# A change to a kernel

A Trainium2 kernel in raw Bass. Each change is traced through the code before it is run; then its result is given, and at the end why.

## The inputs

The reference program's inputs, by name, type and shape:

~~~text
L0_attn_hidden_states: float32 [2, 512, 256]
L0_attn_in_proj_w: float32 [256, 1344]
L0_attn_conv_w: float32 [768, 4]
L0_attn_conv_b: float32 [768]
L0_attn_A_log: float32 [64]
L0_attn_D: float32 [64]
L0_attn_dt_bias: float32 [64]
L0_attn_norm_w: float32 [512]
L0_attn_out_proj_w: float32 [512, 256]
L0_ffn_A: float32 [8, 64, 256]
L0_ffn_Bw: float32 [8, 256, 64]
L0_ffn_Wg: float32 [8, 256]
L1_attn_w_q: float32 [256, 2048]
L1_attn_b_q: float32 [2048]
L1_attn_w_down: float32 [256, 64]
L1_attn_b_down: float32 [64]
L1_attn_w_up: float32 [64, 1024]
L1_attn_b_up: float32 [1024]
L1_attn_w_o: float32 [2048, 256]
L1_attn_b_o: float32 [256]
L1_attn_qn_w: float32 [128]
L1_attn_kn_w: float32 [128]
L1_attn_gate_w: float32 [16, 128, 128]
L1_attn_gate_b: float32 [16, 128]
L1_ffn_router_w: float32 [32, 256]
L1_ffn_e_bias: float32 [32]
L1_ffn_W_gate: float32 [32, 256, 128]
L1_ffn_W_up: float32 [32, 256, 128]
L1_ffn_W_down: float32 [32, 128, 256]
L1_ffn_shared_gate: float32 [256, 256]
L1_ffn_shared_up: float32 [256, 256]
L1_ffn_shared_down: float32 [256, 256]
~~~

## The kernel

This version passes the check below. Parts that the changes do not touch are left out, as marked.

~~~python
from contextlib import ExitStack
import numpy as np
import concourse.bass as bass
from concourse import mybir
F32 = mybir.dt.float32
U32 = mybir.dt.uint32
ALU = mybir.AluOpType
ACT = mybir.ActivationFunctionType
AX = mybir.AxisListType
P = 128
BATCH, SEQ, DM = 2, 512, 256
NT = BATCH * SEQ
TILES = NT // P
HALVES = NT // 512
KD = DM // P
TPH = TILES // HALVES
INTER, HEADS, PDIM, NSTATE, KCONV = 512, 64, 8, 128, 4
# ... lines 18 to 20 left out
Q = 32
# ... lines 22 to 26 left out
AH, HD, NKV, LATENT = 16, 128, 4, 64
KVG = AH // NKV
QKH = AH + NKV
SEL_TOPK, SEL_DIM = 64, 64
SOFTCAP = 30.0
SLOPE = [2.0 ** (-8.0 * (h + 1) / AH) for h in range(AH)]
KEY_COL = [0, 512, 1024, 896]
NCOL = 1280
VW = HD + 1
LATER, TAKEN, FAR = -1e30, -3e38, -1e30
NE, NG, TKG, TOPK, MSCALE = 32, 8, 3, 4, 2.5
CAP = -(-5 * NT // (4 * NE))
SLOTS = NE * CAP
ST = SLOTS // P
EG = 8
EI = 128
LN_EPS = 1e-5
SEMAPHORES = 256
class Signal:
    def __init__(self, ctx, nc, name):
        self.sem = ctx.enter_context(nc.semaphore(name))
        self.n = 0
    def by(self, ins):
        ins.then_inc(self.sem, 1)
        self.n += 1
    def then_wait(self, eng, ins):
        self.by(ins)
        eng.wait_ge(self.sem, self.n)
def spread(ap, axis, n):
    a = ap.unsqueeze(axis)
    shape = list(a.shape)
    shape[axis] = n
# ... lines 59 to 64 stand in the diff
    return dram.rearrange("(k p) n -> p k n", p=P)
def transpose_rows(pe, nc, m, bank, ready, done):
    for h in range(HALVES):
        for k in range(KD):
            for j in range(TPH):
# ... lines 70 to 80 left out
def project_and_convolve(nc, m, a):
    with ExitStack() as ctx:
        sig = lambda name: Signal(ctx, nc, "proj_" + name)
        sb = lambda name, shape: ctx.enter_context(nc.sbuf_tensor("proj_" + name, shape, F32))
# ... lines 85 to 109 left out
        with nc.Block() as block:
            @block.sync
            def _(sp):
                sp.dma_start(m.ident[:, :], a["c_ident"]).then_inc(x_in.sem, 16)
                for h in range(HALVES):
                    sp.dma_start(m.x[:, TPH * h:TPH * (h + 1), :],
                                 rows(a["x"])[:, TPH * h:TPH * (h + 1), :]).then_inc(x_in.sem, 16)
# ... lines 117 to 131 left out
            def _(pool):
# ... lines 133 to 140 left out
                pool.dma_start(m.d_row[:, :], a["L0_attn_D"].partition_broadcast(P)).then_inc(m.const_in.sem, 16)
# ... lines 142 to 174 left out
            def _(sc):
# ... lines 176 to 198 left out
                for n, ct in enumerate(order):
# ... lines 200 to 202 left out
                    nc.scalar.activation(lin[:, n % 2, :], acc[:, n % 2, :], ACT.Identity, scale=0.5,
                                         bias=hb[:, ct:ct + 1])
                    lin_th.by(nc.scalar.activation(th[:, n % 2, :], acc[:, n % 2, :], ACT.Tanh, scale=0.5,
                                                   bias=hb[:, ct:ct + 1]))
# ... lines 207 to 255 left out
def within_chunks(nc, m, a):
    with ExitStack() as ctx:
        sig = lambda name: Signal(ctx, nc, "chunk_" + name)
        sb = lambda name, shape: ctx.enter_context(nc.sbuf_tensor("chunk_" + name, shape, F32))
# ... lines 260 to 272 left out
        with nc.Block() as block:
# ... lines 274 to 319 left out
            def _(sc):
# ... lines 321 to 327 left out
                def intra_out(i):
                    sc.wait_ge(intra_ps.sem, i + 1)
                    src = m.ps[0:Q, 4:8, :].rearrange("t b (h g d) -> t b h g d", g=G, d=PDIM)
                    for g in range(G):
                        dst = m.xc[Q * g:Q * (g + 1), 0:4, P * i:P * (i + 1)]
# ... lines 333 to 383 left out
def carry_states(nc, m, a):
    with ExitStack() as ctx:
        sig = lambda name: Signal(ctx, nc, "state_" + name)
        sb = lambda name, shape: ctx.enter_context(nc.sbuf_tensor("state_" + name, shape, F32))
# ... lines 388 to 393 left out
        sq = sb("sq", [P, INTER])
        ss = sb("ss", [P, TILES])
# ... lines 396 to 407 left out
        dve, pl, wn, mv_ready, rs_ready, resid = (sig(n) for n in ("dve3", "pool3", "wn", "mv_ready", "rs_ready",
                                                                  "resid"))
        tiles = [i // 2 + TPH * (i % 2) for i in range(TILES)]
        with nc.Block() as block:
# ... lines 412 to 467 left out
            def _(sc):
                for n, i in enumerate(tiles):
                    sc.wait_ge(z_ps.sem, n + 1)
                    if n >= 2:
                        sc.wait_ge(gt_ps.sem, n - 1)
                    th_ready.by(nc.scalar.activation(th[:, n % 2, :], m.ps[:, 5, :], ACT.Tanh, scale=0.125))
                    sc.wait_ge(y2.sem, n + 1)
                    ss_ready.by(nc.scalar.activation(sq[:, :], y[:, n % 2, :, :].rearrange("p h d -> p (h d)"),
                                                     ACT.Square, accum_out=ss[:, n:n + 1]))
                    sc.wait_ge(gt_ps.sem, n + 1)
                    gt_sb.by(nc.scalar.copy(gt[:, n % 2, :], m.ps[:, 6, :]))
            @block.vector
            def _(v):
# ... lines 481 to 494 left out
                def normalise(n):
                    i = tiles[n]
                    v.wait_ge(rs_ready.sem, n + 1)
                    v.wait_ge(mv_ready.sem, n + 1)
                    resid.by(nc.vector.tensor_scalar(m.x[:, i, :], r[:, n % 2, :], mv[:, n % 2, 0:1],
                                                     rs[:, n % 2, 0:1], ALU.subtract, ALU.mult))
# ... lines 501 to 586 left out
def lora_experts(nc, m, a):
    with ExitStack() as ctx:
        sig = lambda name: Signal(ctx, nc, "lora_" + name)
        sb = lambda name, shape: ctx.enter_context(nc.sbuf_tensor("lora_" + name, shape, F32))
# ... lines 591 to 603 left out
        hT_ps, hT_sb, y_ps, dve, pl = (sig(n) for n in ("hT_ps", "hT_sb", "y_ps", "dve4", "pool4"))
        mv_ready, rs_ready, x_ready = sig("mv_ready"), sig("rs_ready"), sig("x_ready")
        NJ = LE * LR // P
        with nc.Block() as block:
# ... lines 608 to 676 left out
            def _(v):
# ... lines 678 to 680 left out
                dve.then_wait(v, nc.vector.tensor_reduce(mx[:, :], lps, AX.X, ALU.max))
                ex_in.then_wait(v, nc.vector.tensor_tensor(lg[:, :, :], lps, spread(mx[:, :], 2, LE), ALU.subtract))
                dve.then_wait(v, nc.vector.tensor_scalar(hot[:, :, :], lg[:, :, :], 0.0, None, ALU.is_equal))
                dve.then_wait(v, nc.vector.tensor_tensor(hot[:, :, :], hot[:, :, :], spread(m.first8[:, :], 1, TILES),
                                                         ALU.mult))
                dve.then_wait(v, nc.vector.tensor_reduce(mx[:, :], hot[:, :, :], AX.X, ALU.max))
                dve.then_wait(v, nc.vector.tensor_tensor(hot[:, :, :], hot[:, :, :], spread(mx[:, :], 2, LE),
                                                         ALU.is_equal))
                v.wait_ge(ex_out.sem, 1)
                dve.then_wait(v, nc.vector.tensor_reduce(sm[:, :], ex[:, :, :], AX.X, ALU.add))
# ... lines 691 to 693 left out
                def tail(i):
# ... lines 695 to 697 left out
                    dve.then_wait(v, nc.vector.tensor_tensor(work.r[:, i % 2, :], m.ps[:, 3 + 4 * (i % 2), 0:DM],
# ... lines 699 to 715 left out
            def _(pool):
                for i in range(TILES):
                    ln_scale(nc, pool, m, work, i, pl, mv_ready, rs_ready)
def load_qkv(nc, m, a, sp):
    sp.dma_start(m.w_down[:, :, :], k_tiles(a["L1_attn_w_down"])).then_inc(m.qkv_in.sem, 16)
    sp.dma_start(m.b_down[:, :], a["L1_attn_b_down"].unsqueeze(1), allow_slow_non_contiguous=True
                 ).then_inc(m.qkv_in.sem, 16)
    sp.dma_start(m.w_up[:, :], a["L1_attn_w_up"]).then_inc(m.qkv_in.sem, 16)
    sp.dma_start(m.b_up[:, :], a["L1_attn_b_up"].partition_broadcast(P)).then_inc(m.qkv_in.sem, 16)
# ... lines 725 to 735 stand in the diff
        latT = sb("latT", [LATENT, NT])
        cw = sb("cw", [P, 2, TPH, HD])
# ... lines 738 to 753 stand in the diff
                load_qkv(nc, m, a, sp)
            @block.tensor
            def _(pe):
                pe.wait_ge(m.qkv_in.sem, 16 * QKV_LOADS)
                transpose_rows(pe, nc, m, 0, lambda i: None, xt_ps)
                pe.wait_ge(xt_sb.sem, 4)
                for h in range(HALVES):
                    for k in range(KD):
                        last = nc.tensor.matmul(m.ps[0:LATENT, 4 + h, :], m.w_down[:, k, :],
# ... lines 763 to 837 stand in the diff
                    v_ready.by(nc.vector.tensor_tensor(m.v[:, i, :, 0:HD],
# ... lines 839 to 969 stand in the diff
        yT_ps, yT_sb, g_ps, g_sb, z_ready, gb_ready, dve = (sig(n) for n in (
            "yT_ps", "yT_sb", "g_ps", "g_sb", "z_ready", "gb_ready", "dve7"))
        todo = [(b, h) for b in range(BATCH) for h in range(AH)]
# ... lines 973 to 978 stand in the diff
                def scores(n):
                    b, h = todo[n]
# ... lines 981 to 1000 left out
                def turn(n):
                    pe.wait_ge(y_sb.sem, n + 1)
                    if n >= 1:
                        pe.wait_ge(yT_sb.sem, n)
                    for j in range(TPH):
                        last = nc.tensor.transpose(m.ps[:, 5, P * j:P * (j + 1)], yn[:, n % 2, j, :], m.ident[:, :])
                    yT_ps.by(last)
# ... lines 1008 to 1025 left out
            def _(sc):
                def cap(n):
                    sc.wait_ge(s_ps.sem, n + 1)
# ... lines 1029 to 1032 left out
                def gating(n):
# ... lines 1034 to 1038 left out
                    g_sb.by(nc.scalar.activation(tg[:, n % 2, :], m.ps[:, 6, :], ACT.Tanh,
                                                 bias=gb[:, todo[n][1]:todo[n][1] + 1]))
                sc.wait_ge(gb_ready.sem, 1)
                cap(0)
                for n in range(N):
                    sc.wait_ge(biased.sem, n + 1)
# ... lines 1045 to 1052 left out
            def normalise(v, n):
                v.wait_ge(y_ps.sem, n + 1)
                if n >= 2:
                    v.wait_ge(yT_ps.sem, n - 1)
                y3 = m.ps[:, 3, 0:3 * VW].rearrange("p (j d) -> p j d", d=VW)
                nc.vector.reciprocal(rd[:, n % 2, 0:3], y3[:, :, HD])
                dve.then_wait(v, nc.vector.reciprocal(rd[:, n % 2, 3:4], m.ps[:, 4, HD:HD + 1]))
                nc.vector.scalar_tensor_tensor(yn[:, n % 2, 0:3, :], y3[:, :, 0:HD], 0.5,
                                               spread(rd[:, n % 2, 0:3], 2, HD), ALU.mult, ALU.mult)
                y_sb.by(nc.vector.tensor_scalar(yn[:, n % 2, 3, :], m.ps[:, 4, 0:HD], rd[:, n % 2, 3:4], 0.5,
                                                ALU.mult, ALU.mult))
            @block.vector
            def _(v):
                v.wait_ge(m.attn_in.sem, 16 * ATTN_LOADS)
                gb_ready.by(nc.vector.tensor_scalar(gb[:, :], m.gate_b[:, :], 0.5, None, ALU.mult))
                def finish(n):
                    b, h = todo[n]
                    v.wait_ge(g_sb.sem, n + 1)
                    z_ready.by(nc.vector.scalar_tensor_tensor(m.qT[:, h, SEQ * b:SEQ * (b + 1)], tg[:, n % 2, :], 1.0,
                                                              yT[:, n % 2, :], ALU.add, ALU.mult))
# ... lines 1073 to 1079 stand in the diff
                    if n >= 1:
                        normalise(v, n - 1)
                normalise(v, N - 1)
                finish(N - 2)
                finish(N - 1)
def attention_output(nc, m, a):
    with ExitStack() as ctx:
        sig = lambda name: Signal(ctx, nc, "out_" + name)
        sb = lambda name, shape: ctx.enter_context(nc.sbuf_tensor("out_" + name, shape, F32))
        work = ln_work(sb)
# ... lines 1090 to 1097 stand in the diff
                    for h in range(AH):
                        last = nc.tensor.matmul(m.ps[:, i % 2, 0:DM], m.qT[:, h, P * i:P * (i + 1)], m.w_o[:, h, :],
                                                start=h == 0, stop=h == AH - 1)
# ... lines 1101 to 1107 stand in the diff
                    v.wait_ge(xb.sem, i + 1)
                    if i >= 2:
                        v.wait_ge(x_ready.sem, i - 1)
                    dve.then_wait(v, nc.vector.tensor_tensor(work.r[:, i % 2, :], m.ps[:, i % 2, 0:DM], m.x[:, i, :],
                                                             ALU.add))
                    ln_stats(nc, v, work, i, dve, mv_ready)
                    ln_apply(nc, v, m, work, i, i, rs_ready, x_ready)
            @block.gpsimd
            def _(pool):
                for i in range(TILES):
                    ln_scale(nc, pool, m, work, i, pl, mv_ready, rs_ready)
def load_up_down(nc, m, a, sp):
    for h in range(2):
        e = slice(16 * h, 16 * h + 16)
        for k in range(KD):
            sp.dma_start(m.w_up_e[:, e, k, :], a["L1_ffn_W_up"][e, P * k:P * (k + 1), :].rearrange("e p i -> p e i")
                         ).then_inc(m.up_in.sem, 16)
    for h in range(2):
        e = slice(16 * h, 16 * h + 16)
        sp.dma_start(m.w_down_e[:, e, :], a["L1_ffn_W_down"][e, :, :].rearrange("e i d -> i e d")
                     ).then_inc(m.down_in.sem, 16)
def load_gate(nc, m, a, sp):
    for k in range(KD):
        sp.dma_start(m.w_gate_e[:, :, k, :], a["L1_ffn_W_gate"][:, P * k:P * (k + 1), :].rearrange("e p i -> p e i")
                     ).then_inc(m.gate_in.sem, 16)
# ... lines 1133 to 1139 stand in the diff
        before = sb("before", [P, P])
        every = sb("every", [P, P])
        lower = sb("lower", [P, NG, NG])
# ... lines 1143 to 1149 left out
        top = sb("top", [P, TILES, 8])
# ... lines 1151 to 1159 left out
        sw = sb("sw", [P, ST, NE])
# ... lines 1161 to 1166 left out
        with nc.Block() as block:
            @block.sync
            def _(sp):
                sp.dma_start(rw[:, :], a["L1_ffn_router_w"]).then_inc(c_in.sem, 16)
                sp.dma_start(eb[:, :], a["L1_ffn_e_bias"].partition_broadcast(P)).then_inc(c_in.sem, 16)
                sp.dma_start(before[:, :], a["c_before"]).then_inc(c_in.sem, 16)
                sp.dma_start(lower[:, :, :], a["c_lower"]).then_inc(c_in.sem, 16)
# ... lines 1174 to 1181 stand in the diff
                transpose_rows(pe, nc, m, 0, lambda i: None, xt_ps)
                for k in range(KD):
                    last = nc.tensor.transpose(m.ps[:, 4, NE * k:NE * (k + 1)], rw[:, P * k:P * (k + 1)],
                                               m.ident[0:NE, 0:NE])
# ... lines 1186 to 1215 left out
                pe.wait_ge(m.gate_in.sem, 16 * KD)
                pe.wait_ge(m.up_in.sem, 16 * 2 * KD)
                def down(g):
                    pe.wait_ge(h_ready.sem, g + 1)
                    if g == 0:
                        pe.wait_ge(m.down_in.sem, 32)
# ... lines 1222 to 1266 left out
            def _(pool):
                nc.gpsimd.memset(restart[:, :, 1:], 1.0)
                nc.gpsimd.memset(restart[:, :, 0:1], 0.0)
                ready.by(nc.gpsimd.memset(every[:, :], 1.0))
            @block.vector
            def _(v):
# ... lines 1273 to 1319 left out
                info_ready.then_wait(v, stt(info[:, :, 1:], mk[:, :, :], MSCALE, spread(cnt[:, :], 2, NE), ALU.mult,
# ... lines 1321 to 1339 left out
                    v.wait_ge(gu_ps.sem, 2 * g + 2)
                    h_ready.by(tt(hT[:, EG * CAP * g:EG * CAP * (g + 1)], sg[:, g % 2, :],
                                  m.ps[:, 2 * (g % 2) + 1, 0:EG * CAP], ALU.mult))
# ... lines 1343 to 1349 stand in the diff
        back = sb("back", [P, ST, NT])
        y = sb("y", [P, ST, DM])
        sg = sb("sg", [P, 2, 512])
        hs = sb("hs", [P, KD, NT])
# ... lines 1354 to 1357 left out
        mv_ready, rs_ready, x_ready, dve, pl = (sig(n) for n in ("mv_ready", "rs_ready", "x_ready", "dve10", "pool10"))
        with nc.Block() as block:
            @block.sync
            def _(sp):
                for n, name in enumerate(("gate", "up", "down")):
                    sp.dma_start(w_row[:, n, :, :], k_tiles(a["L1_ffn_shared_" + name])).then_inc(c_in.sem, 16)
                sp.dma_start(token[:, :], a["c_iota"]).then_inc(c_in.sem, 16)
                for i in range(TILES):
                    sp.wait_ge(x_ready.sem, i + 1)
                    sp.dma_start(rows(out)[:, i, :], m.x[:, i, :]).then_inc(m.stored.sem, 16)
                sp.wait_ge(m.stored.sem, 16 * TILES)
            @block.tensor
            def _(pe):
# ... lines 1371 to 1386 left out
                pe.wait_ge(y_sb.sem, ST // 2)
# ... lines 1388 to 1396 left out
                pe.wait_ge(back_ready.sem, ST)
                for i in range(TILES):
# ... lines 1399 to 1402 left out
                    dst = m.ps[:, 4 + i % 2, 0:DM]
# ... lines 1404 to 1423 left out
            def _(v):
# ... lines 1425 to 1435 left out
                for i in range(TILES):
# ... lines 1437 to 1439 left out
                    dve.then_wait(v, nc.vector.tensor_tensor(work.r[:, i % 2, :], m.ps[:, 4 + i % 2, 0:DM],
# ... lines 1441 to 1444 left out
            def _(pool):
                for i in range(TILES):
                    ln_scale(nc, pool, m, work, i, pl, mv_ready, rs_ready)
def constants():
# ... lines 1449 to 1472 left out
    dist = np.zeros((P, NCOL))
# ... lines 1474 to 1479 left out
def build(nc, a, out, upto=99):
    ctx = ExitStack()
    with ctx:
        m = Memory()
        sb = lambda name, shape, dt=F32: ctx.enter_context(nc.sbuf_tensor(name, shape, dt))
        m.ps = ctx.enter_context(nc.psum_tensor("ps", [P, 8, 512], F32))
        m.x = sb("x", [P, TILES, DM])
        m.xT = sb("xT", [P, KD, NT])
        m.ident = sb("ident", [P, P])
# ... lines 1489 to 1496 stand in the diff
            m.b_down = sba("b_down", [LATENT, 1])
            m.b_o = sba("b_o", [P, DM])
            m.gate_b = sba("gate_b", [P, AH])
            m.w_q = sba("w_q", [P, KD, AH * HD])
            first_layer(nc, m, a, upto)
# ... lines 1502 to 1509 stand in the diff
                m.b_up = sbo("b_up", [P, 2 * NKV * HD])
                m.b_q = sbo("b_q", [P, AH * HD])
# ... lines 1512 to 1538 stand in the diff
            m.lw_a = sbl("lw_a", [P, LE * LR // P, DM])
            m.lw_b = sbl("lw_b", [P, KD, LE, LR])
            m.lw_g = sbl("lw_g", [LE, DM])
# ... lines 1542 to 1573 left out
def store(nc, m, out):
    with ExitStack() as ctx:
        stored = Signal(ctx, nc, "stored")
        with nc.Block() as block:
            @block.sync
            def _(sp):
                sp.dma_start(rows(out), m.x[:, :, :]).then_inc(stored.sem, 16)
                sp.wait_ge(stored.sem, 16)
# ... lines 1582 to 1595 left out
~~~

## The check

Each version is built for the chip and then run in the instruction-level simulator with its race detector on. The run must end, and the outputs must be finite and agree with the reference within bounds. A version can fail by a data race, a semaphore race, a deadlock, NaN or inf, wrong values, a read of memory that it has not written, or a refusal by the build. The simulator fills memory that was never written with NaN and refuses most reads of bytes that still belong to an earlier tile.

## Change 1, to the kernel above

~~~diff
--- before.py
+++ after.py
@@ -59,6 +59,19 @@
     return a.broadcast_to(shape)
 class Memory:
     pass
+class Space:
+    def __init__(self, ap):
+        self.ap, self.at = ap, 0
+    def take(self, parts, *shape):
+        n = int(np.prod(shape))
+        assert self.at + n <= self.ap.shape[1], (self.at, n)
+        piece = self.ap[0:parts, self.at:self.at + n]
+        self.at += n
+        names = "abcd"[:len(shape)]
+        if len(shape) > 1:
+            piece = piece.rearrange(f"p ({' '.join(names)}) -> p {' '.join(names)}",
+                                    **{k: v for k, v in zip(names[1:], shape[1:])})
+        return piece
 def rows(dram):
     return dram.rearrange("(i p) d -> p i d", p=P)
 def k_tiles(dram):
@@ -725,11 +738,12 @@
     sp.dma_start(m.b_q[:, :], a["L1_attn_b_q"].partition_broadcast(P)).then_inc(m.qkv_in.sem, 16)
     for k, name in enumerate(("L1_attn_qn_w", "L1_attn_kn_w")):
         sp.dma_start(m.norm_qk[:, k, :], a[name].partition_broadcast(P)).then_inc(m.qkv_in.sem, 16)
+    sp.dma_start(m.dist, a["c_dist"]).then_inc(m.qkv_in.sem, 16)
     sp.dma_start(m.cos_row[:, :, :], a["c_cos"]).then_inc(m.qkv_in.sem, 16)
     sp.dma_start(m.sin_row[:, :, :], a["c_sin"]).then_inc(m.qkv_in.sem, 16)
     sp.dma_start(m.w_q[:, :, :], k_tiles(a["L1_attn_w_q"])).then_inc(m.qkv_in.sem, 16)
-QKV_LOADS = 10
-def make_qkv(nc, m, a):
+QKV_LOADS = 11
+def prepare_attention(nc, m, a):
     with ExitStack() as ctx:
         sig = lambda name: Signal(ctx, nc, "qkv_" + name)
         sb = lambda name, shape: ctx.enter_context(nc.sbuf_tensor("qkv_" + name, shape, F32))
@@ -738,16 +752,21 @@
         sw = sb("sw", [P, 2, TPH, HD])
         qb = sb("qb", [P, 2, QKH, HD])
         t1 = sb("t1", [P, QKH, HD])
-        t2 = sb("t2", [P, QKH, HD])
+        sq = m.cos_row
         ss = sb("ss5", [P, 2, QKH])
         half20 = sb("half20", [P, QKH])
+        s = sb("s", [P, 2, SEQ])
+        top = sb("top", [P, 8])
         xt_ps, xt_sb, lat_ps, lat_sb, tab = (sig(n) for n in ("xt_ps", "xt_sb", "lat_ps", "lat_sb", "tab"))
-        q_ps, kv_ps, qb_ready, v_ready, sq_ready = (sig(n) for n in ("q_ps", "kv_ps", "qb_ready", "v_ready",
-                                                                    "sq_ready"))
-        sum_ready, rs_ready, cos_ready, sin_ready = (sig(n) for n in ("sum_ready", "rs_ready", "cos_ready",
-                                                                     "sin_ready"))
-        rot, normed, turned, qk_sb, pl, ones = (sig(n) for n in ("rot", "normed", "turned", "qk_sb", "pool5", "ones"))
+        q_ps, kv_ps, qb_ready, v_ready, squared = (sig(n) for n in ("q_ps", "kv_ps", "qb_ready", "v_ready",
+                                                                   "squared"))
+        rs_ready, cos_ready, sin_ready, rot, normed = (sig(n) for n in ("rs_ready", "cos_ready", "sin_ready", "rot",
+                                                                       "normed"))
+        turned, qk_sb, pl, ones = (sig(n) for n in ("turned", "qk_sb", "pool5", "ones"))
+        s_ps, s_sb, causal, dropped, kept, s_turned, biased, dve = (sig(n) for n in (
+            "s_ps", "s_sb", "causal", "dropped", "kept", "s_turned", "biased", "dve6"))
         NG = QKH // 4
+        LAST = TILES + 3
         with nc.Block() as block:
             @block.sync
             def _(sp):
@@ -763,75 +782,105 @@
                                                 m.xT[:, k, 512 * h:512 * (h + 1)], start=k == 0, stop=k == KD - 1)
                     lat_ps.by(last)
                 pe.wait_ge(lat_sb.sem, 2)
-                def turn(i):
-                    pe.wait_ge(normed.sem, i + 1)
-                    for g in range(NG):
-                        n = NG * i + g
-                        if n >= 2:
-                            pe.wait_ge(qk_sb.sem, n - 1)
-                        for j in range(4):
-                            last = nc.tensor.transpose(m.ps[:, 6 + n % 2, P * j:P * (j + 1)],
-                                                       qb[:, i % 2, 4 * g + j, :], m.ident[:, :])
-                        turned.by(last)
-                for i in range(TILES):
+                def project(i):
+                    t = slice(P * i, P * (i + 1))
                     if i >= 1:
                         pe.wait_ge(qb_ready.sem, 2 * i)
                         pe.wait_ge(v_ready.sem, i)
-                    t = slice(P * i, P * (i + 1))
+                    for c in range(2):
+                        last = nc.tensor.matmul(m.ps[:, 4 + c, :], latT[:, t], m.w_up[:, 512 * c:512 * (c + 1)],
+                                                start=True, stop=True)
+                    kv_ps.by(last)
                     for c in range(4):
                         for k in range(KD):
                             last = nc.tensor.matmul(m.ps[:, c, :], m.xT[:, k, t], m.w_q[:, k, 512 * c:512 * (c + 1)],
                                                     start=k == 0, stop=k == KD - 1)
-                    q_ps.by(last)
-                    for c in range(2):
-                        last = nc.tensor.matmul(m.ps[:, 4 + c, :], latT[:, t], m.w_up[:, 512 * c:512 * (c + 1)],
-                                                start=True, stop=True)
-                    kv_ps.by(last)
+                        if c == 3:
+                            q_ps.by(last)
+                        if i >= 1:
+                            turn(i - 1, c)
                     if i >= 1:
-                        turn(i - 1)
-                turn(TILES - 1)
+                        turn(i - 1, 4)
+                def turn(i, g):
+                    if g == 0:
+                        pe.wait_ge(normed.sem, i + 1)
+                    n = NG * i + g
+                    if n >= 1:
+                        pe.wait_ge(qk_sb.sem, n)
+                    for j in range(4):
+                        last = nc.tensor.transpose(m.ps[:, 6, P * j:P * (j + 1)], qb[:, i % 2, 4 * g + j, :],
+                                                   m.ident[:, :])
+                    turned.by(last)
+                def select_scores(i):
+                    b, j = i // TPH, i % TPH
+                    pe.wait_ge(qk_sb.sem, NG * (i + 1))
+                    if i >= 2:
+                        pe.wait_ge(biased.sem, i - 1)
+                    s_ps.by(nc.tensor.matmul(m.ps[:, 7, 0:P * (j + 1)], m.qT[0:SEL_DIM, 0, P * i:P * (i + 1)],
+                                             m.kT[0:SEL_DIM, 0, SEQ * b:SEQ * b + P * (j + 1)], start=True, stop=True))
+                def select_turn(i):
+                    pe.wait_ge(kept.sem, i + 1)
+                    if i + 1 < TILES:
+                        pe.wait_ge(s_sb.sem, i + 2)
+                    for k in range(i % TPH + 1):
+                        last = nc.tensor.transpose(m.ps[:, 7, P * k:P * (k + 1)], s[:, i % 2, P * k:P * (k + 1)],
+                                                   m.ident[:, :])
+                    s_turned.by(last)
+                for i in range(LAST):
+                    if 2 <= i < TILES + 2:
+                        select_scores(i - 2)
+                    if i < TILES:
+                        project(i)
+                    elif i == TILES:
+                        for g in range(NG):
+                            turn(TILES - 1, g)
+                    if i >= 3:
+                        select_turn(i - 3)
             @block.scalar
             def _(sc):
                 for h in range(HALVES):
                     sc.wait_ge(lat_ps.sem, h + 1)
                     lat_sb.by(nc.scalar.activation(latT[:, 512 * h:512 * (h + 1)], m.ps[0:LATENT, 4 + h, :],
                                                    ACT.Identity, bias=m.b_down[:, 0:1]))
-                def copy_turned(i):
-                    for g in range(NG):
-                        n = NG * i + g
-                        sc.wait_ge(turned.sem, n + 1)
-                        dst = (m.qT[:, 4 * g:4 * g + 4, P * i:P * (i + 1)] if g < 4
-                               else m.kT[:, :, P * i:P * (i + 1)])
-                        qk_sb.by(nc.scalar.copy(dst, m.ps[:, 6 + n % 2, :].rearrange("p (j t) -> p j t", t=P)))
-                for i in range(TILES):
-                    sc.wait_ge(qb_ready.sem, 2 * i + 2)
-                    if i >= 1:
-                        sc.wait_ge(rot.sem, i)
-                    sq_ready.by(nc.scalar.activation(t1[:, :, :], qb[:, i % 2, :, :], ACT.Square))
-                    if i >= 1:
-                        copy_turned(i - 1)
-                copy_turned(TILES - 1)
+                def copy_turned(i, g):
+                    sc.wait_ge(turned.sem, NG * i + g + 1)
+                    dst = (m.qT[:, 4 * g:4 * g + 4, P * i:P * (i + 1)] if g < 4 else m.kT[:, :, P * i:P * (i + 1)])
+                    qk_sb.by(nc.scalar.copy(dst, m.ps[:, 6, :].rearrange("p (j t) -> p j t", t=P)))
+                for i in range(LAST):
+                    if 2 <= i < TILES + 2:
+                        w = P * ((i - 2) % TPH + 1)
+                        sc.wait_ge(s_ps.sem, i - 1)
+                        if i >= 4:
+                            sc.wait_ge(s_turned.sem, i - 3)
+                        s_sb.by(nc.scalar.copy(s[:, i % 2, 0:w], m.ps[:, 7, 0:w]))
+                    if 1 <= i <= TILES:
+                        for g in range(NG):
+                            copy_turned(i - 1, g)
+                    if i < TILES:
+                        sc.wait_ge(qb_ready.sem, 2 * i + 2)
+                        if i >= 2:
+                            sc.wait_ge(normed.sem, i - 1)
+                        for h in range(QKH):
+                            if squared.n >= TPH:
+                                sc.wait_ge(squared.sem, squared.n - TPH + 1)
+                            squared.by(nc.scalar.activation(sq[:, squared.n % TPH, :], qb[:, i % 2, h, :], ACT.Square,
+                                                            accum_out=ss[:, i % 2, h:h + 1]))
             @block.vector
             def _(v):
                 v.wait_ge(m.qkv_in.sem, 16 * QKV_LOADS)
                 copy_transposed(v, nc.vector.tensor_copy, m, 0, xt_ps, xt_sb)
-                for s in range(2):
-                    nc.vector.tensor_tensor(cw[:, s, :, :], m.cos_row[:, :, :], spread(m.norm_qk[:, s, :], 1, TPH),
+                for n in range(2):
+                    nc.vector.tensor_tensor(cw[:, n, :, :], m.cos_row[:, :, :], spread(m.norm_qk[:, n, :], 1, TPH),
                                             ALU.mult)
                     for o in range(2):
-                        last = nc.vector.tensor_tensor(sw[:, s, :, o::2], m.sin_row[:, :, o::2],
-                                                       spread(m.norm_qk[:, s, 1 - o::2], 1, TPH), ALU.mult)
+                        last = nc.vector.tensor_tensor(sw[:, n, :, o::2], m.sin_row[:, :, o::2],
+                                                       spread(m.norm_qk[:, n, 1 - o::2], 1, TPH), ALU.mult)
                     tab.by(last)
                 v.wait_ge(tab.sem, 2)
-                for i in range(TILES):
-                    j = i % TPH
+                def add_bias(i):
                     b = qb[:, i % 2, :, :]
                     if i >= 2:
                         v.wait_ge(turned.sem, NG * (i - 1))
-                    v.wait_ge(q_ps.sem, i + 1)
-                    qb_ready.by(nc.vector.tensor_tensor(b[:, 0:16, :].rearrange("p h d -> p (h d)"),
-                                                        m.ps[:, 0:4, :].rearrange("p b n -> p (b n)"), m.b_q[:, :],
-                                                        ALU.add))
                     v.wait_ge(kv_ps.sem, i + 1)
                     qb_ready.by(nc.vector.tensor_tensor(b[:, 16:20, :].rearrange("p h d -> p (h d)"), m.ps[:, 4, :],
                                                         m.b_up[:, 0:512], ALU.add))
@@ -839,131 +888,101 @@
                                                        m.ps[:, 5, :].rearrange("p (g d) -> p g d", d=HD),
                                                        m.b_up[:, 512:1024].rearrange("p (g d) -> p g d", d=HD),
                                                        ALU.add))
-                    v.wait_ge(sq_ready.sem, i + 1)
-                    sum_ready.then_wait(v, nc.vector.tensor_reduce(ss[:, i % 2, :], t1[:, :, :], AX.X, ALU.add))
-                    for s, h0, h1 in ((0, 0, 16), (1, 16, 20)):
+                    v.wait_ge(q_ps.sem, i + 1)
+                    qb_ready.by(nc.vector.tensor_tensor(b[:, 0:16, :].rearrange("p h d -> p (h d)"),
+                                                        m.ps[:, 0:4, :].rearrange("p b n -> p (b n)"), m.b_q[:, :],
+                                                        ALU.add))
+                def sin_part(i):
+                    b, j = qb[:, i % 2, :, :], i % TPH
+                    v.wait_ge(qb_ready.sem, 2 * i + 2)
+                    if i >= 1:
+                        v.wait_ge(rot.sem, i)
+                    for n, h0, h1 in ((0, 0, 16), (1, 16, 20)):
                         for o in range(2):
                             last = nc.vector.tensor_tensor(t1[:, h0:h1, o::2], b[:, h0:h1, 1 - o::2],
-                                                           spread(sw[:, s, j, o::2], 1, h1 - h0), ALU.mult)
-                    sin_ready.then_wait(v, last)
-                    v.wait_ge(cos_ready.sem, i + 1)
-                    rot.then_wait(v, nc.vector.tensor_tensor(t2[:, :, :], t2[:, :, :], t1[:, :, :], ALU.add))
+                                                           spread(sw[:, n, j, o::2], 1, h1 - h0), ALU.mult)
+                    sin_ready.by(last)
+                def normalise(i):
+                    v.wait_ge(rot.sem, i + 1)
                     v.wait_ge(rs_ready.sem, i + 1)
-                    normed.by(nc.vector.tensor_tensor(b, t2[:, :, :], spread(ss[:, i % 2, :], 2, HD), ALU.mult))
-            @block.gpsimd
-            def _(pool):
-                ones.by(nc.gpsimd.memset(m.v[:, :, :, HD:HD + 1], 1.0))
-                ones.then_wait(pool, nc.gpsimd.memset(half20[:, :], -0.5))
-                pool.wait_ge(tab.sem, 2)
-                for i in range(TILES):
-                    j = i % TPH
-                    pool.wait_ge(qb_ready.sem, 2 * i + 2)
-                    if i >= 1:
-                        pool.wait_ge(normed.sem, i)
-                    for s, h0, h1 in ((0, 0, 16), (1, 16, 20)):
-                        last = nc.gpsimd.tensor_tensor(t2[:, h0:h1, :], qb[:, i % 2, h0:h1, :],
-                                                       spread(cw[:, s, j, :], 1, h1 - h0), ALU.mult)
-                    cos_ready.by(last)
-                    pool.wait_ge(sum_ready.sem, i + 1)
-                    pl.then_wait(pool, nc.gpsimd.tensor_scalar(ss[:, i % 2, :], ss[:, i % 2, :], 1.0 / HD, 1e-6,
-                                                               ALU.mult, ALU.add))
-                    rs_ready.by(nc.gpsimd.tensor_tensor(ss[:, i % 2, :], ss[:, i % 2, :], half20[:, :], ALU.pow))
-def select_keys(nc, m, a):
-    with ExitStack() as ctx:
-        sig = lambda name: Signal(ctx, nc, "sel_" + name)
-        sb = lambda name, shape: ctx.enter_context(nc.sbuf_tensor("sel_" + name, shape, F32))
-        s = sb("s", [P, 2, SEQ])
-        top = sb("top", [P, 8])
-        s_ps, s_sb, causal, dropped, kept, turned, biased, dve = (sig(n) for n in (
-            "s_ps", "s_sb", "causal", "dropped", "kept", "turned6", "biased", "dve6"))
-        with nc.Block() as block:
-            @block.sync
-            def _(sp):
-                load_attention(nc, m, a, sp)
-            @block.tensor
-            def _(pe):
-                def turn(i):
-                    j = i % TPH
-                    pe.wait_ge(kept.sem, i + 1)
-                    if i >= 1:
-                        pe.wait_ge(biased.sem, i)
-                    for k in range(j + 1):
-                        last = nc.tensor.transpose(m.ps[:, 2, P * k:P * (k + 1)], s[:, i % 2, P * k:P * (k + 1)],
-                                                   m.ident[:, :])
-                    turned.by(last)
-                for i in range(TILES):
-                    b, j = i // TPH, i % TPH
-                    if i >= 2:
-                        pe.wait_ge(s_sb.sem, i - 1)
-                    s_ps.by(nc.tensor.matmul(m.ps[:, i % 2, 0:P * (j + 1)], m.qT[0:SEL_DIM, 0, P * i:P * (i + 1)],
-                                             m.kT[0:SEL_DIM, 0, SEQ * b:SEQ * b + P * (j + 1)], start=True, stop=True))
-                    if i >= 1:
-                        turn(i - 1)
-                turn(TILES - 1)
-            @block.scalar
-            def _(sc):
-                for i in range(TILES):
-                    w = P * (i % TPH + 1)
-                    sc.wait_ge(s_ps.sem, i + 1)
-                    if i >= 2:
-                        sc.wait_ge(turned.sem, i - 1)
-                    s_sb.by(nc.scalar.copy(s[:, i % 2, 0:w], m.ps[:, i % 2, 0:w]))
-            def keep_self(pool, i):
-                j = i % TPH
-                diagonal = s[:, i % 2, P * j:P * (j + 1)]
-                pool.wait_ge(dropped.sem, i + 1)
-                kept.by(nc.gpsimd.affine_select(diagonal, diagonal, [[-1, P]], ALU.not_equal, 0.0, base=0,
-                                                channel_multiplier=1))
-            @block.gpsimd
-            def _(pool):
-                for i in range(TILES):
-                    j = i % TPH
-                    diagonal = s[:, i % 2, P * j:P * (j + 1)]
-                    pool.wait_ge(s_sb.sem, i + 1)
-                    causal.by(nc.gpsimd.affine_select(diagonal, diagonal, [[-1, P]], ALU.is_ge, LATER, base=0,
-                                                      channel_multiplier=1))
-                    if i >= 1:
-                        keep_self(pool, i - 1)
-                keep_self(pool, TILES - 1)
-            @block.vector
-            def _(v):
-                v.wait_ge(m.attn_in.sem, 16 * ATTN_LOADS)
-                def bias(i):
-                    b, j = i // TPH, i % TPH
-                    v.wait_ge(turned.sem, i + 1)
-                    for k in range(j + 1):
-                        c = KEY_COL[k] + P * (j - k)
-                        last = nc.vector.scalar_tensor_tensor(m.bias[:, b, c:c + P], m.ps[:, 2, P * k:P * (k + 1)],
-                                                              FAR, m.dist[:, c:c + P], ALU.mult, ALU.add)
-                    biased.by(last)
-                for i in range(TILES):
+                    normed.by(nc.vector.tensor_tensor(qb[:, i % 2, :, :], qb[:, i % 2, :, :],
+                                                      spread(ss[:, i % 2, :], 2, HD), ALU.mult))
+                def keep_best(i):
                     w = P * (i % TPH + 1)
                     v.wait_ge(causal.sem, i + 1)
                     for _ in range(SEL_TOPK // 8):
                         dve.then_wait(v, nc.vector.max(top[:, :], s[:, i % 2, 0:w]))
                         dve.then_wait(v, nc.vector.match_replace(s[:, i % 2, 0:w], top[:, :], s[:, i % 2, 0:w], TAKEN))
                     dropped.by(nc.vector.tensor_scalar(s[:, i % 2, 0:w], s[:, i % 2, 0:w], TAKEN / 2, None, ALU.is_gt))
-                    if i >= 1:
-                        bias(i - 1)
-                bias(TILES - 1)
+                def bias(i):
+                    b, j = i // TPH, i % TPH
+                    v.wait_ge(s_turned.sem, i + 1)
+                    for k in range(j + 1):
+                        c = KEY_COL[k] + P * (j - k)
+                        last = nc.vector.scalar_tensor_tensor(m.bias[b][:, c:c + P], m.ps[:, 7, P * k:P * (k + 1)],
+                                                              FAR, m.dist[:, c:c + P], ALU.mult, ALU.add)
+                    biased.by(last)
+                for i in range(LAST):
+                    if i < TILES:
+                        add_bias(i)
+                        sin_part(i)
+                    if 2 <= i < TILES + 2:
+                        keep_best(i - 2)
+                    if i < TILES:
+                        normalise(i)
+                    if i >= 3:
+                        bias(i - 3)
+            @block.gpsimd
+            def _(pool):
+                ones.by(nc.gpsimd.memset(m.v[:, :, :, HD:HD + 1], 1.0))
+                ones.then_wait(pool, nc.gpsimd.memset(half20[:, :], -0.5))
+                pool.wait_ge(tab.sem, 2)
+                def diagonal(i):
+                    j = i % TPH
+                    return s[:, i % 2, P * j:P * (j + 1)]
+                for i in range(LAST):
+                    if 2 <= i < TILES + 2:
+                        pool.wait_ge(s_sb.sem, i - 1)
+                        causal.by(nc.gpsimd.affine_select(diagonal(i - 2), diagonal(i - 2), [[-1, P]], ALU.is_ge,
+                                                          LATER, base=0, channel_multiplier=1))
+                    if i < TILES:
+                        j = i % TPH
+                        b = qb[:, i % 2, :, :]
+                        pool.wait_ge(sin_ready.sem, i + 1)
+                        pool.wait_ge(squared.sem, QKH * (i + 1))
+                        for n, h0, h1 in ((0, 0, 16), (1, 16, 20)):
+                            last = nc.gpsimd.tensor_tensor(b[:, h0:h1, :], b[:, h0:h1, :],
+                                                           spread(cw[:, n, j, :], 1, h1 - h0), ALU.mult)
+                        cos_ready.then_wait(pool, last)
+                        rot.by(nc.gpsimd.tensor_tensor(b, b, t1[:, :, :], ALU.add))
+                        pl.then_wait(pool, nc.gpsimd.tensor_scalar(ss[:, i % 2, :], ss[:, i % 2, :], 1.0 / HD, 1e-6,
+                                                                   ALU.mult, ALU.add))
+                        rs_ready.by(nc.gpsimd.tensor_tensor(ss[:, i % 2, :], ss[:, i % 2, :], half20[:, :], ALU.pow))
+                    if 2 <= i < TILES + 2:
+                        pool.wait_ge(dropped.sem, i - 1)
+                        kept.by(nc.gpsimd.affine_select(diagonal(i - 2), diagonal(i - 2), [[-1, P]], ALU.not_equal,
+                                                        0.0, base=0, channel_multiplier=1))
 def load_attention(nc, m, a, sp):
-    sp.dma_start(m.dist[:, :], a["c_dist"]).then_inc(m.attn_in.sem, 16)
     sp.dma_start(m.gate_b[:, :], a["L1_attn_gate_b"].rearrange("h e -> e h"), allow_slow_non_contiguous=True
                  ).then_inc(m.attn_in.sem, 16)
-    sp.dma_start(m.gate_w[:, :, :], a["L1_attn_gate_w"].rearrange("h d e -> d h e")).then_inc(m.attn_in.sem, 16)
-    sp.dma_start(m.w_o[:, :, :], a["L1_attn_w_o"].rearrange("(h d) n -> d h n", d=P)).then_inc(m.attn_in.sem, 16)
-    sp.dma_start(m.b_o[:, :], a["L1_attn_b_o"].partition_broadcast(P)).then_inc(m.attn_in.sem, 16)
-ATTN_LOADS = 5
+    for h in range(2):
+        sp.dma_start(m.gate_w[:, 8 * h:8 * h + 8, :],
+                     a["L1_attn_gate_w"][8 * h:8 * h + 8, :, :].rearrange("h d e -> d h e")).then_inc(m.attn_in.sem, 16)
+    sp.dma_start(m.w_o[:, :, :], a["L1_attn_w_o"].rearrange("(h d) n -> d h n", d=P)).then_inc(m.wo_in.sem, 16)
+    sp.dma_start(m.b_o[:, :], a["L1_attn_b_o"].partition_broadcast(P)).then_inc(m.wo_in.sem, 16)
+ATTN_LOADS = 3
 def attend(nc, m, a):
     with ExitStack() as ctx:
         sig = lambda name: Signal(ctx, nc, "att_" + name)
         sb = lambda name, shape: ctx.enter_context(nc.sbuf_tensor("att_" + name, shape, F32))
-        t = sb("t", [P, 2, NCOL])
-        p = sb("p", [P, 2, NCOL])
         rd = sb("rd", [P, 2, TPH])
-        yn = sb("yn", [P, 2, TPH, HD])
-        yT = sb("yT", [P, 2, SEQ])
-        tg = sb("tg", [P, 2, SEQ])
+        c = 0
+        parts = []
+        for n in (NCOL, NCOL, SEQ, SEQ, SEQ):
+            parts.append(m.rows[:, c:c + 2 * n].rearrange("p (u n) -> p u n", u=2))
+            c += 2 * n
+        t, p, yn, yT, tg = parts
+        yn = yn.rearrange("p u (j d) -> p u j d", d=HD)
         gb = sb("gb", [P, AH])
         s_ps, capped, biased, p_ready, y_ps, y_sb = (sig(n) for n in ("s_ps", "capped", "biased", "p_ready", "y_ps",
                                                                      "y_sb"))
@@ -973,6 +992,10 @@
         N = len(todo)
         flat = m.ps[:, 0:3, :].rearrange("p b n -> p (b n)")
         with nc.Block() as block:
+            @block.sync
+            def _(sp):
+                load_attention(nc, m, a, sp)
+                load_gate(nc, m, a, sp)
             @block.tensor
             def _(pe):
                 pe.wait_ge(m.attn_in.sem, 16 * ATTN_LOADS)
@@ -1073,7 +1096,7 @@
                 for n in range(N):
                     b, h = todo[n]
                     v.wait_ge(capped.sem, n + 1)
-                    biased.by(nc.vector.scalar_tensor_tensor(t[:, n % 2, :], m.bias[:, b, :], SLOPE[h] / SOFTCAP,
+                    biased.by(nc.vector.scalar_tensor_tensor(t[:, n % 2, :], m.bias[b], SLOPE[h] / SOFTCAP,
                                                              t[:, n % 2, :], ALU.mult, ALU.add))
                     if n >= 2:
                         finish(n - 2)
@@ -1090,8 +1113,12 @@
         o_ps, mv_ready, rs_ready, x_ready, xb, dve, pl = (sig(n) for n in ("o_ps", "mv_ready", "rs_ready", "x_ready",
                                                                           "xb", "dve8", "pool8"))
         with nc.Block() as block:
+            @block.sync
+            def _(sp):
+                load_up_down(nc, m, a, sp)
             @block.tensor
             def _(pe):
+                pe.wait_ge(m.wo_in.sem, 32)
                 for i in range(TILES):
                     if i >= 2:
                         pe.wait_ge(mv_ready.sem, i - 1)
@@ -1101,7 +1128,7 @@
                     o_ps.by(last)
             @block.vector
             def _(v):
-                v.wait_ge(m.attn_in.sem, 16 * ATTN_LOADS)
+                v.wait_ge(m.wo_in.sem, 32)
                 for i in range(TILES):
                     xb.by(nc.vector.tensor_tensor(m.x[:, i, :], m.x[:, i, :], m.b_o[:, :], ALU.add))
                     v.wait_ge(o_ps.sem, i + 1)
@@ -1133,7 +1160,8 @@
 def route_and_run_experts(nc, m, a):
     with ExitStack() as ctx:
         sig = lambda name: Signal(ctx, nc, "moe_" + name)
-        sb = lambda name, shape: ctx.enter_context(nc.sbuf_tensor("moe_" + name, shape, F32))
+        space = Space(m.free)
+        sb = lambda name, shape: space.take(*shape)
         rw = sb("rw", [NE, DM])
         rT = sb("rT", [P, KD, NE])
         eb = sb("eb", [P, NE])
@@ -1174,8 +1202,6 @@
                 sp.dma_start(iota[:, :], a["c_iota"][:, 0:CAP]).then_inc(c_in.sem, 16)
                 sp.dma_start(own[:, :, :], a["c_own"]).then_inc(c_in.sem, 16)
                 sp.dma_start(info[:, :, 0:1], a["c_token"], allow_slow_non_contiguous=True).then_inc(c_in.sem, 16)
-                load_gate(nc, m, a, sp)
-                load_up_down(nc, m, a, sp)
             @block.tensor
             def _(pe):
                 pe.wait_ge(c_in.sem, 16 * 7)
@@ -1343,7 +1369,8 @@
 def combine_and_store(nc, m, a, out):
     with ExitStack() as ctx:
         sig = lambda name: Signal(ctx, nc, "end_" + name)
-        sb = lambda name, shape: ctx.enter_context(nc.sbuf_tensor("end_" + name, shape, F32))
+        spaces = [Space(m.free), Space(m.weights), Space(m.kv)]
+        sb = lambda name, shape: next(s for s in spaces if s.at + int(np.prod(shape[1:])) <= s.ap.shape[1]).take(*shape)
         w_row = sb("w_row", [P, 3, KD, DM])
         wT = sb("wT", [P, 3, KD, DM])
         token = sb("token", [P, NT])
@@ -1489,8 +1516,8 @@
         m.half = sb("half", [P, 1])
         m.wz_in, m.late_in, m.const_in = (Signal(ctx, nc, n) for n in ("wz_in", "late_in", "const_in"))
         m.lora_in, m.qkv_in, m.attn_in = (Signal(ctx, nc, n) for n in ("lora_in", "qkv_in", "attn_in"))
-        m.gate_in, m.up_in, m.down_in, m.stored, m.slots_ready = (Signal(ctx, nc, n) for n in (
-            "gate_in", "up_in", "down_in", "stored", "slots_ready"))
+        m.wo_in, m.gate_in, m.up_in, m.down_in, m.stored, m.slots_ready = (Signal(ctx, nc, n) for n in (
+            "wo_in", "gate_in", "up_in", "down_in", "stored", "slots_ready"))
         with ExitStack() as attention:
             sba = lambda name, shape: attention.enter_context(nc.sbuf_tensor(name, shape, F32))
             m.w_down = sba("w_down", [P, KD, LATENT])
@@ -1502,8 +1529,12 @@
             if upto < 5:
                 return store(nc, m, out)
             m.qT = sba("qT", [P, AH, NT])
-            m.kT = sba("kT", [P, NKV, NT])
-            m.v = sba("v", [P, TILES, NKV, VW])
+            m.kv = sba("kv", [P, NKV * NT + TILES * NKV * VW])
+            m.kT = m.kv[:, 0:NKV * NT].rearrange("p (g t) -> p g t", t=NT)
+            m.v = m.kv[:, NKV * NT:].rearrange("p (i g d) -> p i g d", g=NKV, d=VW)
+            bias = sba("bias", [P, BATCH, NCOL])
+            m.bias = [bias[:, b, :] for b in range(BATCH)]
+            m.dist = m.bias[1]
             with ExitStack() as once:
                 sbo = lambda name, shape: once.enter_context(nc.sbuf_tensor(name, shape, F32))
                 m.w_up = sbo("w_up", [LATENT, 2 * NKV * HD])
@@ -1512,27 +1543,24 @@
                 m.norm_qk = sbo("norm_qk", [P, 2, HD])
                 m.cos_row = sbo("cos_row", [P, TPH, HD])
                 m.sin_row = sbo("sin_row", [P, TPH, HD])
-                make_qkv(nc, m, a)
-            m.gate_w = sba("gate_w", [P, AH, HD])
+                prepare_attention(nc, m, a)
             m.w_o = m.w_q[:, :, :].rearrange("p k (h n) -> p (k h) n", n=DM)
-            m.bias = sba("bias", [P, BATCH, NCOL])
-            m.dist = sba("dist", [P, NCOL])
-            select_keys(nc, m, a)
+            m.gate_w = m.xT[:, :, :].rearrange("p k (h e) -> p (k h) e", e=HD)
+            m.weights = sba("weights", [P, 2 * NE * DM])
+            m.rows = m.weights[:, 0:NE * DM]
+            m.w_gate_e = m.weights[:, NE * DM:].rearrange("p (e k i) -> p e k i", k=KD, i=EI)
+            m.w_up_e = m.kv[:, 0:NE * KD * EI].rearrange("p (e k i) -> p e k i", k=KD, i=EI)
+            m.w_down_e = m.rows.rearrange("p (e d) -> p e d", d=DM)
             attend(nc, m, a)
             attention_output(nc, m, a)
-        if upto < 9:
-            return store(nc, m, out)
-        nc.all_engine_barrier(sems_to_clear=range(m.slots_ready.sem.num + 1, SEMAPHORES))
-        m.yT = sb("yT", [P, KD, SLOTS])
-        m.w_gate_e = sb("w_gate_e", [P, NE, KD, EI])
-        m.slot_token = sb("slot_token", [P, ST])
-        m.slot_weight = sb("slot_weight", [P, ST])
-        with ExitStack() as experts:
-            sbe = lambda name, shape: experts.enter_context(nc.sbuf_tensor(name, shape, F32))
-            m.w_up_e = sbe("w_up_e", [P, NE, KD, EI])
-            m.w_down_e = sbe("w_down_e", [P, NE, DM])
+            nc.all_engine_barrier(sems_to_clear=range(m.slots_ready.sem.num + 1, SEMAPHORES))
+            spare = m.qT[:, :, :].rearrange("p h t -> p (h t)")
+            m.yT = spare[:, 0:KD * SLOTS].rearrange("p (k s) -> p k s", k=KD)
+            m.free = spare[:, KD * SLOTS:]
+            m.slot_token = sba("slot_token", [P, ST])
+            m.slot_weight = sba("slot_weight", [P, ST])
             route_and_run_experts(nc, m, a)
-        combine_and_store(nc, m, a, out)
+            combine_and_store(nc, m, a, out)
 def first_layer(nc, m, a, upto):
         with ExitStack() as lora:
             sbl = lambda name, shape: lora.enter_context(nc.sbuf_tensor(name, shape, F32))
~~~

### Trace

1. Hunks in order.
 - `Space`: carves a flat AP into pieces.
 - `load_qkv`: adds the `m.dist` load, `QKV_LOADS` 10 to 11.
 - `prepare_attention`: merges projection and key selection. `sq = m.cos_row`, new `s`, `top`, banks 6 and 7, and signals `squared`, `s_turned`, `kept`, `biased`.
 - `load_attention`: 3 loads on `attn_in`, 2 on `wo_in`.
 - `attend`: buffers cut from `m.rows`; sp issues `load_attention` and `load_gate`.
 - `attention_output`: sp issues `load_up_down`; PE and DVE wait for `wo_in` 32.
 - route and combine: tiles come from `m.free`, `m.weights`, `m.kv`; the loads leave route.
 - `build`: `m.kv`, `m.dist = m.bias[1]`, and aliases over `w_q`, `xT`, `kv`, `weights`, `qT`.

2. Load counts. `load_qkv` issues w_down, b_down, w_up, b_up, b_q, two norms, dist, cos, sin, w_q: 11. `attn_in` gets gate_b plus two gate_w: 3. `wo_in` gets 32. Gate gives 32, up 4 DMAs = 64, down 32, matching route's waits. `wo_in` through `down_in` precede `slots_ready`, so the clear from `slots_ready.sem.num + 1` leaves them alone.

3. Does `prepare_attention` fit? Words per partition: x 2048, xT 2048, ident 128, half 1, w_down 128, b_down 1, b_o 256, gate_b 16, w_q 4096, qT 16384, kv 4096+4128 = 8224, bias 2560: 35890. The `once` tensors: 1024+1024+2048+256+512+512 = 5376, giving 41266. Local: latT 1024, cw 1024, sw 1024, qb 5120, t1 2560, ss 40, half20 20, s 1024, top 8 = 11844. Total 53110 words = 212440 bytes. The Trainium skill, on SBUF size, gives about 208 KiB usable. It fits by a few hundred bytes, and aligning the tiny tensors stays within that.

4. Alias sizes. `m.rows` is 8192 words; t and p take 5120, the three SEQ pairs 3072: exactly 8192. `w_up_e` needs 8192 of kv's 8224. `gate_w` on xT and `w_o` on w_q are 16 rows each of 128 and 256. `m.free` is 16384 - 2560 = 13824. In combine, w_row, wT and token reach 4096, `back` (10240) moves to `m.weights`, and the later printed tiles fit. Route's full tile list is left out. Each alias is written in a later Block than the final read of its old contents.

5. Does `m.dist` being `m.bias[1]` destroy a distance before it is read? `c = KEY_COL[k] + P*(j-k)` gives 0,128,256,384 for k=0, 512,640,768 for k=1, 1024,1152 for k=2, 896 for k=3: ten disjoint blocks covering 1280. Batch 0 reads all before batch 1 writes: `bias(4)` waits for `s_turned` 5, which PE raises after its wait for `biased` 4, and batch 1 reads and writes each block once in the same instruction. Closed.

6. `sq = m.cos_row`: DVE reads cos_row for `cw`, then has `v.wait_ge(tab.sem, 2)` before any `qb_ready`. The first Square waits for `qb_ready` 2. Its four rows are reused under `squared.n - TPH + 1`: instruction 4 waits for 1. `ss[:, i % 2]` is rewritten at i=2 after `normed` 1. Pool's in-place cosine waits for `sin_ready` i+1 and `squared` 20(i+1), so both readers of raw qb are finished. t1's rewrite waits for `rot` i.

7. Projection on PE. Trip 0 writes banks 4,5 after `lat_sb` 2, and 0..3 after `xt_sb` 4. Trip 1 waits for `qb_ready` 2 and `v_ready` 1. `turn(0,0)` waits for `normed` 1, produced in DVE trip 0; each later turn waits for `qk_sb` n, so bank 6 is drained. Scalar trip 1 copies turns 0..4 before its squares, while q_ps 2 needs only turns 0..2. No cycle. At trip 4, `select_scores(2)` waits for `qk_sb` 15 (scalar trip 3) and `biased` 1 (DVE trip 3), both reachable.

8. Bank 7 has two kinds of writer: score matmuls and `select_turn`. Scalar reads the former, `bias` the latter. Middle trip, PE trip 6: `select_scores(4)` waits for `biased` 3, so bias(2) has drained the bank. Then `select_turn(3)` waits for `kept` 4 and `s_sb` 5, so scores(4) are copied. The transposes are safe from bias(2) because of the score matmul's wait ahead of them on PE.

9. Does that cover the last trips? PE trip 9: `select_scores(7)` waits for `biased` 6, so bias(5) is done. `select_turn(6)` then writes bank 7 columns 0..383 and raises `s_turned` to 7. PE trip 10: the guard `2 <= i < TILES + 2` is false, so no `select_scores(8)` runs. `select_turn(7)` has `pe.wait_ge(kept.sem, 8)`; `if i + 1 < TILES` is false, so no further wait. It transposes into bank 7 columns 0..511.

10. Is bias(6), the reader of bank 7, ordered before it? DVE trip 9 runs `keep_best(7)` first, whose final instruction raises `dropped` to 8; only afterwards comes `bias(6)`, which waits for `s_turned` 7 and reads bank 7 in three instructions. Pool trip 9 waits for `dropped` 8 and raises `kept` to 8. So the chain releasing `select_turn(7)` branches off DVE before bias(6). Nothing on PE waits for `biased` 7.

11. Could another signal close it? `s_sb` 8 comes before causal and keep_best(7), hence before bias(6). `normed` and `qb_ready` stopped at trip 7. The removed selection code had `if i >= 1: pe.wait_ge(biased.sem, i)` in its turn; the replacement lacks it. The TensorE writes and VectorE reads are unordered on the same bank and the same bytes. The Trainium skill's PSUM page makes a same-bank, same-quadrant overlap of TensorE and VectorE a collision and asks for a semaphore guard per bank.

12. The `s` buffer: scalar trip 4 overwrites slot 0 after `s_turned` 1, so select_turn(0) has read it; trip 9 waits for `s_turned` 6. Closed. A deadlock is not seen, since every final wait has its producer.

13. Weighing: the space margin is thin but holds, and the aliases hold where printed. The last `select_turn` is unordered with bias(6) in every build, though a physical overlap depends on timing. A race detector following semaphore order should report it inside `prepare_attention`, before any output exists. Forecast: a data race on PSUM bank 7.

Verdict before the run: it fails with a data race (chance of passing: 6 in 100).

### Result

The version failed with a data race.

~~~text
PsumBankConflict: PSUM bank conflict (core 0): PE WRITE(ps) and the earlier DVE READ(ps) both use PSUM bank 7, partitions 0-31, and nothing orders them: the earlier instruction is DVE instruction #494 and engine PE is only synchronized with DVE instructions through #491.
Prior Instruction I-3800 : DVE TensorScalarPtr out=[dt.float32@bias_set+2304:[[2560, 128], [1, 128]]] in=[dt.float32@ps_set+3840:[[4096, 128], [1, 128]], -1000000000000000000000000000000, dt.float32@bias_set+2304:[[2560, 128], [1, 128]]] op0=AluOpType.mult reverse0=False op1=AluOpType.add reverse1=False apply_transpose=False is_tensor_scalar_addr=False is_scalar_tensor_tensor=True is_tensor_tensor_scan=False negate_second_output=False  update:S[qkv_biased]++1
Current Instruction I-2929 :  PE Matmult wait:S[qkv_kept]>=8 out=[dt.float32@ps_set+3584:[[4096, 128], [1, 128]]] in=[dt.float32@ident_set:[[128, 128], [1, 128]], dt.float32@qkv_s_set+512:[[1024, 128], [1, 128]]] start_tensor_calc=True stop_tensor_calc=True is_transpose=True tile_size=(128, 128) tile_position=(0, 0) 
~~~

## Trying a fix

Steps 9 to 11 found this. The PE write at `ps_set+3584`, waiting for `qkv_kept` 8, is `select_turn(7)`. DVE #494, reading `ps_set+3840` and raising `qkv_biased`, is the third instruction of `bias(6)`; PE knows DVE only through #491, the `dropped` instruction of `keep_best(7)`. Missing is a wait for `biased` 7.

~~~diff
--- before.py
+++ after.py
@@ -823,4 +823,6 @@
                     if i + 1 < TILES:
                         pe.wait_ge(s_sb.sem, i + 2)
+                    else:
+                        pe.wait_ge(biased.sem, i)
                     for k in range(i % TPH + 1):
                         last = nc.tensor.transpose(m.ps[:, 7, P * k:P * (k + 1)], s[:, i % 2, P * k:P * (k + 1)],
~~~

For i = 7 the new branch waits for `biased` 7, raised by `bias(6)`, so the read ends before the transposes. Earlier turns follow a score matmul that waited for the same count. No cycle arises: `bias(6)` needs only `s_turned` 7, raised in PE trip 9. No memory or semaphore is added. The remaining risk is a fault the race hid in later phases, above all the left-out tile list of the route phase against `m.free`. Chance of passing: 82 in 100.

The patched version passed the check.

The pass confirms the missing order and the forecast that no cycle arises; the patched version was not run on a chip. The patch cures the fault and gives up only the unsafe overlap of the last transposes with `bias(6)`. Two phrases are loose to the point of error: `select_turn(0)` follows `select_scores(1)`, which has no `biased` wait and needs none, and `bias(6)` does not need "only `s_turned` 7", since `keep_best(7)` comes first on DVE. No other printed place needs mending.

## Why change 1 failed

TensorE and VectorE accesses to one PSUM bank and quadrant must be ordered; the rule is in the message and in the Trainium skill's page on PSUM. Before the change, the turn had bank 2 to itself and, from tile 1 on, `pe.wait_ge(biased.sem, i)`. A chip is exposed too: an overlap raises `PSUM_COLLISION`, and the four transposes also overwrite the columns `bias(6)` reads. Chip timing was not run.

The trace in hindsight. Steps 10 and 11 decided it, and both hold. The pair in the message touches different columns, 256 to 383 against 0 to 127, but the transposes together cover 0 to 511 against reads of 0 to 383, so step 11's "same bytes" holds for the whole turn. The pass of the patched version settles, for the simulator, that the tensors fit, that the aliases hold and that there is no deadlock; it does not measure the margin. Step 4 leaned on left-out tile lists of route and combine.

To carry over. When a software-pipelined loop lets one stage's wait protect another stage's write to a shared PSUM bank, run the drain trips where the first stage is guarded off and check which wait still covers the write.
